# A change to a kernel

A Trainium2 kernel in raw Bass. Each change is traced through the code before it is run; then its result is given, and at the end why.

## The inputs

From the reference program:

~~~python
kernel_name = 'mk_gnn_resnorm_d2_gnn_r8_8c7efd'
~~~

The reference program's inputs, by name, type and shape:

~~~text
x: float32 [6250, 160]
src: int32 [200000]
dst: int32 [200000]
edge_attr_4: float32 [200000, 4]
edge_attr_8: float32 [200000, 8]
node_vec1: float32 [6250, 1]
L0_gnn_W_sc_s: float32 [64, 64]
L0_gnn_W_sc_v: float32 [32, 32]
L0_gnn_W1_s: float32 [64, 64]
L0_gnn_W1_v: float32 [32, 32]
L0_gnn_W2_s: float32 [96, 64]
L0_gnn_W2_v: float32 [96, 32]
L0_gnn_W3: float32 [96, 1]
L0_gnn_fcW1: float32 [8, 64]
L0_gnn_fcW2: float32 [64, 192]
L1_gnn_W1: float32 [64, 64]
L1_gnn_W2: float32 [32, 64]
L1_gnn_W3: float32 [64, 32]
L1_gnn_W4: float32 [32, 32]
L1_gnn_W5: float32 [32, 32]
L1_gnn_Ws: float32 [64, 64]
L1_gnn_Wv: float32 [32, 32]
~~~

## The kernel

This version passes the check below. Parts that the changes do not touch are left out, as marked.

~~~python
from contextlib import ExitStack
import numpy as np
import concourse.bass as bass
from concourse import mybir
ALU = mybir.AluOpType
ACT = mybir.ActivationFunctionType
F32 = mybir.dt.float32
I32 = mybir.dt.int32
BF16 = mybir.dt.bfloat16
AX = mybir.AxisListType
P = 128
NODES, EDGES = 6250, 200000
MUL0, MUL1 = 64, 32
D = MUL0 + 3 * MUL1
NY = 4
RAD, HID = 8, 64
WNUM = 2 * MUL0 + 2 * MUL1
CH = 7
CHUNK = CH * P
NCH = -(-EDGES // CHUNK)
RING = 4
assert NCH % RING == 0
TILES = NCH * CH
EPAD = TILES * P
WIN = P // NY
REAL_TILES = -(-EDGES // P)
LAST_ROWS = EDGES - (REAL_TILES - 1) * P
FRONT = (CH + 1) // 2
SPAN = FRONT * P
G = 7
NT = -(-NODES // P)
NG = NT // G
PAIRS = [(a, b) for b in range(3) for a in range(3)]
TERMS = len(PAIRS) - 1
K_HALF = TERMS * RAD
assert 2 * K_HALF <= P
STEP_EDGES = RING * CHUNK
SUB = RAD * STEP_EDGES // P
XT_RING = 3
assert NG * G == NT and NG % XT_RING == 1
LOOPS = NCH // RING
ROW = NY * D
BLOCKS = ROW // P
PIECE = 512
TOTAL_ROWS = (LOOPS - 1) * PIECE
BATCH = 5
EARLY = 2
LATE = TOTAL_ROWS // PIECE - EARLY * BATCH
LATE_STEPS = -(-LATE // RING)
EARLY_NODES = EARLY * BATCH * PIECE // NY
assert TOTAL_ROWS >= (NODES + WIN) * NY
PROD = 2 * D
OUTS = (1 + D, D)
INV3, INV6 = 1 / np.sqrt(3.0), 1 / np.sqrt(6.0)
MIX = 1 / np.sqrt(MUL0 + MUL1)
C1 = np.sqrt(3.0 / (MUL0 + 2 * MUL1))
LIN_S, LIN_V = 1 / np.sqrt(MUL0), 1 / np.sqrt(MUL1)
NEIGHBORS = 10.0
EPS = 1e-5
TURN = 2 * np.pi
TURN_HI = 6.28125
TURN_MID = float(np.float32(TURN - TURN_HI))
TURN_LO = float(TURN - TURN_HI - TURN_MID)
ROUND = 1.5 * 2.0**23
PI_IN = 3.1415925
def split_in_three(nc, dve, value, rest, parts):
    nc.vector.tensor_copy(parts[:, 0, :], value)
    dve.drain()
    nc.vector.tensor_tensor(rest, value, parts[:, 0, :], ALU.subtract)
    dve.drain()
    nc.vector.tensor_copy(parts[:, 1, :], rest)
    dve.drain()
    nc.vector.tensor_tensor(rest, rest, parts[:, 1, :], ALU.subtract)
    dve.drain()
    return nc.vector.tensor_copy(parts[:, 2, :], rest)
def store_parts(eng, keep, i, b, parts, stored):
    eng.dma_start(keep["radial_parts"].rearrange("(l a p j) -> l p a j", a=3, p=P, j=SUB)[
        bass.ds(i * 3 + b, 1)].rearrange("l p a j -> (l p) a j"), parts).then_inc(stored, 16)
def load_and_embed(nc, io, keep):
    with ExitStack() as ctx:
        def sb(name, shape, dt=F32):
            return ctx.enter_context(nc.sbuf_tensor(name, shape, dt))
        def sem(name):
            return ctx.enter_context(nc.semaphore(name))
# ... lines 85 to 101 left out
        banks = ctx.enter_context(nc.psum_tensor("embed_banks", [P, G, 512], F32))
# ... lines 103 to 127 left out
        def _(sp):
            def load_columns(g):
                h, cols = g % XT_RING, slice(g * (G * P), (g + 1) * (G * P))
                sp.dma_start(xt_a[:, h, :], io["x_t"][0:P, cols]).then_inc(xt_in[h], 16)
                sp.dma_start(xt_b[:, h, :], io["x_t"][P:D, cols]).then_inc(xt_in[h], 16)
            def clear(k):
                rows = keep["total0"][k * (BATCH * PIECE):(k + 1) * (BATCH * PIECE), :]
                sp.dma_start(rows.rearrange("(k p r) f -> p k (r f)", p=P, r=PIECE // P),
                             keep["zeros"][:].unsqueeze(1).broadcast_to([P, BATCH, PIECE // P * D])
                             ).then_inc(keep["early_zeros"], 16)
            sp.dma_start(embed_a[:], io["embed_a"]).then_inc(embed_in, 16)
            sp.dma_start(embed_b[:], io["embed_b"]).then_inc(embed_in, 16)
            load_columns(0)
            sp.dma_start(keep["attr"][:], io["attr"]).then_inc(attr_in, 16)
            load_columns(1)
            load_columns(2)
            for name, place in weights:
                sp.dma_start(place[:], io[name]).then_inc(weights_in, 16)
            for i in range(2):
                sp.dma_start(raw[:, i * SUB:(i + 1) * SUB], io["radial"][i]).then_inc(raw_in, 16)
            for g in range(XT_RING, NG):
                sp.wait_ge(embedded, (g - XT_RING + 1) * G)
                load_columns(g)
            sp.wait_ge(split, 1)
            for i in range(2):
                for b in range(3):
                    store_parts(sp, keep, i, b, parts[:, :, i * SUB:(i + 1) * SUB], parts_stored)
            sp.wait_ge(zeros_made, 1)
            clear(0)
            sp.wait_ge(rows_stored, 16 * NG)
            for k in range(1, EARLY):
                clear(k)
            sp.dma_start(keep["y"][:, TILES // 2:, :], io["y"][:, TILES // 2:, :]).then_inc(keep["y_in"], 16)
            sp.wait_ge(parts_stored, 32 * 3)
        @block.tensor
        def _(pe):
            pe.wait_ge(embed_scaled, 2)
            def embed_group(g, i, h):
                pe.wait_ge(xt_in[h], i * 32 + 32)
                for t in range(G):
                    pe.wait_ge(self_out, g * G + (t + 1))
                    out = banks[:, t, 0:2 * D].rearrange("p (a f) -> p a f", a=2)
                    cols = slice(t * P, t * P + P)
                    pe.matmul(out[:, :, 0:P], xt_a[:, h, cols], embed_a[:], start=True, stop=True)
                    pe.matmul(out[:, :, P:], xt_b[:, h, cols], embed_b[:], start=True, stop=True).then_inc(embedded, 1)
            with pe.Fori(0, NG // XT_RING) as i:
                for h in range(XT_RING):
                    embed_group(i * XT_RING + h, i, h)
            embed_group(NG - 1, NG // XT_RING, 0)
        @block.scalar
        def _(act):
            act.wait_ge(zeros_made, 1)
            nc.scalar.activation(warm[:], keep["zeros"][:, 0:1], ACT.Copy)
            act.wait_ge(attr_in, 16)
            with act.Fori(0, NG) as g:
                for t in range(G):
                    n = g * G + t
                    act.wait_ge(embedded, n + 1)
                    nc.scalar.activation(keep["rows"][:, bass.ds(n, 1), :].rearrange("p t f -> p (t f)"),
                                         banks[:, t, 0:D], ACT.Copy, scale=keep["attr"][:, bass.ds(n, 1)]
                                         ).then_inc(rows_out, 1)
                act.wait_ge(rows_out, g * G + G)
                act.dma_start(keep["src_table"].rearrange("(t p) f -> p t f", p=P)[:, bass.ds(g * G, G), :],
                              keep["rows"][:, bass.ds(g * G, G), :]).then_inc(rows_stored, 16)
            act.wait_ge(rows_stored, 16 * NG)
        @block.vector
        def _(dve):
# ... lines 195 to 197 left out
            dve.wait_ge(embed_in, 32)
            nc.vector.tensor_scalar(embed_a[0:MUL0], embed_a[0:MUL0], float(LIN_S), None, ALU.mult)
            nc.vector.tensor_scalar(embed_a[MUL0:], embed_a[MUL0:], float(LIN_V), None,
                                    ALU.mult).then_inc(embed_scaled, 1)
            nc.vector.tensor_scalar(embed_b[:], embed_b[:], float(LIN_V), None, ALU.mult).then_inc(embed_scaled, 1)
            dve.wait_ge(chunks_in, 16)
            nc.vector.tensor_reduce(range_rows[:, :, 0], dst_chunks[:], AX.X, ALU.min)
            nc.vector.tensor_reduce(range_rows[:, :, 1], dst_chunks[:], AX.X, ALU.max).then_inc(ranges_made, 1)
            dve.wait_ge(attr_in, 16)
            def take_self(groups):
                with dve.Fori(*groups) as g:
                    for t in range(G):
                        n = g * G + t
                        dve.wait_ge(rows_out, n + 1)
                        nc.vector.tensor_scalar(keep["sc"][:, bass.ds(n, 1), :].rearrange("p t f -> p (t f)"),
                                                banks[:, t, D:2 * D], keep["attr"][:, bass.ds(n, 1)], None,
                                                ALU.mult).then_inc(self_out, 1)
            take_self((0, 2))
# ... lines 216 to 220 left out
            dve.drain()
            nc.vector.tensor_reduce(least[:, 0, 0:LOOPS], keep["first_node"][:].rearrange("p (l r) -> p l r", r=RING),
                                    AX.X, ALU.min)
            reach, at = 1, 0
# ... lines 225 to 232 left out
            dve.drain()
            nc.vector.tensor_copy(keep["ready"][:], least[:, at, 0:LOOPS])
            take_self((3, 4))
            dve.wait_ge(dst_in, 16)
            nc.vector.tensor_copy(keep["dst"][:], dst_int[:])
            take_self((4, 5))
            dve.wait_ge(weights_in, 16 * len(weights))
            nc.vector.tensor_scalar(keep["fc2"][:], keep["fc2"][:], float(1 / np.sqrt(HID)), None, ALU.mult)
            split_in_three(nc, dve, fc1_rows[:], fc1_rest[:], fc1_parts)
            dve.drain()
            nc.vector.tensor_scalar(fc1_rows[:], fc1_parts[:, 0, :], fc1_masks[:, 0:1], None, ALU.mult)
            dve.drain()
            nc.vector.scalar_tensor_tensor(fc1_rows[:], fc1_parts[:, 1, :], fc1_masks[:, 1:2], fc1_rows[:],
# ... lines 246 to 251 left out
            dve.drain()
            nc.vector.tensor_scalar(keep["map0"][:, :, 0:1], keep["map0"][:, :, 0:1], 0.1, None, ALU.mult)
            take_self((5, NG))
        @block.gpsimd
        def _(pool):
            pool.dma_start(dst_chunks[:], io["dst_chunks"]).then_inc(chunks_in, 16)
            pool.dma_start(keep["src"][:], io["src"]).then_inc(src_in, 16)
            pool.dma_start(dst_int[:], io["dst"]).then_inc(dst_in, 16)
            pool.wait_ge(ranges_made, 1)
            pool.dma_start(keep["range_table"].rearrange("a (p q) -> (a p) q", q=4),
                           range_rows[:].rearrange("p a b -> p (a b)")).then_inc(ranges_stored, 16)
            pool.wait_ge(ranges_stored, 16)
            pool.dma_start(keep["ranges"][:], keep["range_table"].broadcast_to([P, 2 * NCH])).then_inc(ranges_in, 16)
            pool.wait_ge(embedded, 3 * G)
            pool.dma_start(keep["y"][:, 0:TILES // 2, :], io["y"][:, 0:TILES // 2, :]).then_inc(y_front_in, 16)
            pool.wait_ge(y_front_in, 16)
            pool.wait_ge(src_in, 16)
            pool.wait_ge(dst_in, 16)
            pool.wait_ge(ranges_in, 16)
def sum_over_edges(nc, io, keep, layer, result=None):
    weighted = layer == 0
    table = keep["src_table"] if weighted else keep["x1_table"]
    total = keep["total0"] if weighted else keep["total1"]
    width = PROD if weighted else D
    with ExitStack() as ctx:
        def sb(name, shape, dt=F32):
            return ctx.enter_context(nc.sbuf_tensor(f"{name}{layer}", shape, dt))
        def sem(name):
            return ctx.enter_context(nc.semaphore(f"{name}{layer}"))
        def psum(name, shape):
            return ctx.enter_context(nc.psum_tensor(f"{name}{layer}", shape, F32))
        gathered = sb("gathered", [P, RING, CH, D])
        spread = sb("spread", [P, 2, CH, P])
        if weighted:
            late_chosen = sb("late_chosen", [P, CH, WIN])
        base = sb("base", [P, 1])
        slab = sb("slab", [P, D])
        sums = sb("sums", [P, ROW])
        turned = sb("turned", [P, ROW])
# ... lines 291 to 297 left out
        if weighted:
            product = sb("product", [P, 2, CH, PROD])
            radial = sb("radial", [2 * K_HALF, 2, SPAN], BF16)
            raw = sb("raw", [P, SUB])
            rest = sb("rest", [P, SUB])
            parts = sb("parts", [P, 3, SUB], BF16)
            hidden = sb("hidden", [2 * HID, SPAN])
            hid_bank = psum("hid_bank", [2 * HID, 512])
            w_banks = psum("w_banks", [P, 4, 512])
            chosen = w_banks[:, 2, 512 - CH * WIN:].rearrange("p (k n) -> p k n", n=WIN)
        else:
            chosen = psum("chosen", [P, 512])[:, 0:CH * WIN].rearrange("p (k n) -> p k n", n=WIN)
            late_chosen = chosen
        rows_in = [sem(f"rows_in_slot{q}_") for q in range(RING)]
        radial_in = [sem("radial_in_even"), sem("radial_in_odd")]
        hid_ready = sem("hid_ready")
        hid_active = sem("hid_active")
        w_ready = sem("w_ready")
        w_used = sem("w_used")
        chunk_summed = sem("chunk_summed")
        spread_ready = sem("spread_ready")
        more_spread = sem("more_spread")
        window_ready = sem("window_ready")
        window_added = sem("window_added")
        slab_in = sem("slab_in")
        slab_stored = sem("slab_stored")
        all_stored = sem("all_stored")
        late_rows_seen = sem("late_rows_seen")
        totals_complete = sem("totals_complete")
        sums_in = sem("sums_in")
        transposed = sem("transposed")
        turned_out = sem("turned_out")
        mapped = sem("mapped")
        results_out = sem("results_out")
        relus_used = sem("relus_used")
        var_ready = sem("var_ready")
        std_ready = sem("std_ready")
        normed = sem("normed")
        result_stored = sem("result_stored")
        late_zeros = sem("late_zeros")
        next_zeros = sem("next_zeros")
        x_in = sem("x_in")
        raw_in = sem("raw_in")
        split = sem("split")
        parts_stored = sem("parts_stored")
        block = ctx.enter_context(nc.Block())
        node_map = keep["map0"] if weighted else keep["map1"]
        outs = OUTS[layer]
        results = map_bank[:, P:P + outs]
        banks_of = [[0, 1], [4, 5], [6], [2, 3]]
        NB = len(banks_of)
        def node_counter(eng, name):
            counter = eng.alloc_register(f"{name}{layer}")
            eng.reg_mov(counter, 0)
            return counter
        def tile_of(eng, counter):
            return eng.snap(counter, min_val=0, max_val=NT - 1)
        def if_ready(eng, i, counter, work):
            ready = eng.value_load(keep["ready"][0:1, bass.ds(i, 1)])
            tile = tile_of(eng, counter)
            with eng.If(ready > tile):
                work(tile)
                eng.reg_add(counter, counter, 1)
        def if_begun(eng, begun, counter, work):
            first, tile = eng.snap(begun), tile_of(eng, counter)
            with eng.If(first > tile):
                work(tile)
                eng.reg_add(counter, counter, 1)
        def over_rest(eng, counter, *works):
            with eng.Fori(tile_of(eng, counter), NT) as tile:
                for work in works:
                    work(tile)
        def over_chunks(eng, step):
            with eng.Fori(0, NCH // RING - 1) as i:
                for h in range(RING):
                    step(i * RING + h, i, h)
            for h in range(RING):
                step(NCH - RING + h, NCH // RING - 1, h)
        def is_last(c, ahead):
            return isinstance(c, int) and c + ahead >= NCH
        def lap(i, h, ring):
            return i * (RING // ring) + (h // ring + 1)
        def bounds(eng, c, addressed=False):
            known = dict(min_val=0, max_val=NODES - 1) if addressed else {}
            lo = eng.value_load(keep["ranges"][0:1, bass.ds(c * 2, 1)], **known)
            hi = eng.value_load(keep["ranges"][0:1, bass.ds(c * 2 + 1, 1)], **known)
            return lo, hi
        def rows_landed(c, i, h):
            if isinstance(c, int) and c == NCH - 1:
                return 16 * ((lap(i, h, RING) - 1) * CH + REAL_TILES - (NCH - 1) * CH)
            return lap(i, h, RING) * (16 * CH)
        @block.gpsimd
        def _(pool):
            for c in range(NCH):
                h = c % RING
                if c >= RING:
                    if weighted:
                        pool.wait_ge(w_used, (c - RING + 1) * NB)
                    else:
                        pool.wait_ge(chunk_summed, c - RING + 1)
                for k in range(min(CH, REAL_TILES - c * CH)):
                    t = c * CH + k
                    rows = P if t < REAL_TILES - 1 else LAST_ROWS
                    pool.indirect_dma_start(
                        gathered[0:rows, h, k, :], None, table,
                        bass.IndirectOffsetOnAxis(keep["src"][0:rows, t:t + 1], axis=0),
                    ).then_inc(rows_in[h], 16)
        @block.sync
        def _(sp):
            passes = sp.alloc_register(f"sp_passes{layer}")
            sp.reg_mov(passes, 0)
            if weighted:
                sp.wait_ge(keep["early_zeros"], 16 * EARLY)
            sp.dma_start(slab[:], total[0:P, :]).then_inc(slab_stored, 16)
            begun = node_counter(sp, "sp_begun")
            def load_node(tile):
                n = sp.snap(passes)
                sp.wait_ge(slab_stored, n * 16 + 16)
                sp.sem_inc(totals_complete, 1)
                sp.wait_ge(transposed, tile + 1)
                sp.dma_start(sums[:], total[0:NT * P * NY, :].rearrange("(t p d) f -> t p (d f)", p=P, d=NY)[
                    bass.ds(tile, 1)].rearrange("t p f -> p (t f)")).then_inc(sums_in, 16)
            cleared = sp.alloc_register(f"sp_cleared{layer}")
            sp.reg_mov(cleared, 0)
            def clear(piece):
                sp.dma_start(total[bass.ds((piece + EARLY * BATCH) * PIECE, PIECE), :].rearrange(
                    "(p r) f -> p (r f)", p=P), keep["zeros"][:]).then_inc(late_zeros, 16)
            def next_piece():
                return sp.snap(cleared, min_val=0, max_val=LATE - 1)
            def add_windows(c, early=False):
                lo, hi = bounds(sp, c, addressed=True)
                if early:
                    with sp.If(sp.snap(cleared) < LATE):
                        clear(next_piece())
                        sp.reg_add(cleared, cleared, 1)
                    with sp.If(hi >= EARLY_NODES - WIN):
                        with sp.If(sp.snap(cleared) < LATE):
                            with sp.Fori(next_piece(), LATE) as piece:
                                clear(piece)
                            sp.reg_mov(cleared, LATE)
                        sp.wait_ge(late_zeros, 16 * LATE)
                        sp.sem_inc(late_rows_seen, 1)
                with sp.Fori(lo, hi + 1, WIN) as base:
                    n = sp.snap(passes)
                    rows = total[bass.ds(base * NY, P), :]
                    sp.wait_ge(slab_stored, n * 16 + 16)
                    sp.dma_start(slab[:], rows).then_inc(slab_in, 16)
                    sp.wait_ge(window_added, n + 2)
                    sp.dma_start(rows, slab[:]).then_inc(slab_stored, 16)
                    sp.reg_add(passes, passes, 1)
            def loop_step(i, early=False):
                if_ready(sp, i, begun, load_node)
                for h in range(RING):
                    add_windows(i * RING + h, early)
            if weighted:
                with sp.Fori(0, LATE_STEPS) as i:
                    loop_step(i, early=True)
                sp.wait_ge(late_zeros, 16 * LATE)
            with sp.Fori(LATE_STEPS if weighted else 0, LOOPS) as i:
                loop_step(i)
            over_rest(sp, begun, load_node)
            n = sp.snap(passes)
            sp.wait_ge(slab_stored, n * 16 + 16)
            sp.sem_inc(all_stored, 1)
        @block.tensor
        def _(pe):
            def make_hidden(c, i, h):
                pe.wait_ge(radial_in[h % 2], lap(i, h, 2) * 16)
                if not (isinstance(c, int) and c == 0):
                    pe.wait_ge(hid_active, c)
                pe.matmul(hid_bank[:, 0:SPAN], keep["fc1"][:], radial[:, h % 2, :],
                          start=True, stop=True).then_inc(hid_ready, 1)
            def make_weights(c):
                pe.wait_ge(hid_active, c + 1)
                for banks, tiles in (((0, 1), (0, 4, 1, 5)), ((2, 3), (6, 2, 3))):
                    if not (isinstance(c, int) and c == 0):
                        pe.wait_ge(w_used, (c - 1) * NB + (banks[1] + 1))
                    for k in tiles:
                        b = next(b for b in banks if k in banks_of[b])
                        j = banks_of[b].index(k)
                        part = slice(0, HID) if k < FRONT else slice(HID, 2 * HID)
                        at = k % FRONT * P
                        mm = pe.matmul(w_banks[:, b, j * WNUM:(j + 1) * WNUM], hidden[part, at:at + P],
                                       keep["fc2"][part, :], start=True, stop=True)
                        if k == banks_of[b][-1]:
                            mm.then_inc(w_ready, 1)
            passes = pe.alloc_register(f"pe_passes{layer}")
            extra = pe.alloc_register(f"pe_extra{layer}")
            pe.reg_mov(passes, 0)
            pe.reg_mov(extra, 0)
            def sum_window(h, n, made, count):
                pe.wait_ge(window_added, n + 1)
                pe.wait_ge(made, count)
                for k in range(CH):
                    mm = pe.matmul(window[:, 0:width], spread[:, h % 2, k, :],
                                   product[:, h % 2, k, :] if weighted else gathered[:, h, k, :],
                                   start=(k == 0), stop=(k == CH - 1))
                mm.then_inc(window_ready, 1)
                pe.reg_add(passes, passes, 1)
            def sum_windows(c, i, h):
                if not weighted:
                    pe.wait_ge(rows_in[h], rows_landed(c, i, h))
                if weighted:
                    sum_window(h, pe.snap(passes), w_used, (c + 1) * NB)
                else:
                    sum_window(h, pe.snap(passes), spread_ready, c + 1)
                lo, hi = bounds(pe, c)
                with pe.If(hi - lo >= WIN):
                    with pe.Fori(lo + WIN, hi + 1, WIN):
                        sum_window(h, pe.snap(passes), more_spread, pe.snap(extra) + 1)
                        pe.reg_add(extra, extra, 1)
            def turn_node(tile):
                pe.wait_ge(sums_in, tile * 16 + 16)
                pe.wait_ge(results_out, tile + 1)
                for k in range(BLOCKS):
                    out = turn_bank[:, k * P:(k + 1) * P] if k < BLOCKS - 1 else map_bank[:, 0:P]
                    mm = pe.transpose(out, sums[:, k * P:(k + 1) * P], keep["identity"][:])
                mm.then_inc(transposed, 1)
            def map_node(tile):
                pe.wait_ge(turned_out, tile + 1)
                for k in range(BLOCKS):
                    mm = pe.matmul(results, turned[:, k * P:(k + 1) * P], node_map[:, k, :],
                                   start=(k == 0), stop=(k == BLOCKS - 1))
                mm.then_inc(mapped, 1)
            begun, done = node_counter(pe, "pe_begun"), node_counter(pe, "pe_done")
            pe.sem_inc(transposed, 1)
            if weighted:
                make_hidden(0, 0, 0)
                make_weights(0)
                make_hidden(1, 0, 1)
            def step(c, i, h):
                if weighted and not is_last(c, 1):
                    make_weights(c + 1)
                if weighted and not is_last(c, 2):
                    make_hidden(c + 2, i, h + 2)
                sum_windows(c, i, h)
                if h == 1:
                    if_ready(pe, i, begun, turn_node)
                if h == 2:
                    if_begun(pe, begun, done, map_node)
            over_chunks(pe, step)
            over_rest(pe, begun, turn_node, map_node)
        @block.scalar
        def _(act):
            def turn_out(tile):
                act.wait_ge(transposed, tile + 2)
                nc.scalar.copy(turned[:, 0:512], turn_bank[:])
                nc.scalar.copy(turned[:, 512:], map_bank[:, 0:P]).then_inc(turned_out, 1)
            def take_results(tile):
                act.wait_ge(mapped, tile + 1)
                if weighted:
                    nc.scalar.copy(keep["rows"][:, bass.ds(tile, 1), :].rearrange("p t f -> p (t f)"), results[:, 1:])
                    nc.scalar.copy(keep["angle"][:, bass.ds(tile, 1)], results[:, 0:1]).then_inc(results_out, 1)
                else:
                    act.wait_ge(relus_used, tile + 1)
                    nc.scalar.activation(relus[:], results, ACT.Relu).then_inc(results_out, 1)
            begun, done = node_counter(act, "act_begun"), node_counter(act, "act_done")
            act.sem_inc(results_out, 1)
            if not weighted:
                closed = node_counter(act, "act_closed")
                def close_node(tile):
                    act.wait_ge(var_ready, tile + 1)
                    nc.scalar.activation(norm[:, 1:2], norm[:, 0:1], ACT.Sqrt).then_inc(std_ready, 1)
                    act.wait_ge(normed, tile + 1)
                    act.dma_start(result.rearrange("(t p) f -> p t f", p=P)[:, bass.ds(tile, 1), :],
                                  keep["rows"][:, bass.ds(tile, 1), :]).then_inc(result_stored, 16)
                def finish_nodes(c, i, h):
                    if h == 1:
                        if_ready(act, i, begun, turn_out)
                    if h == 2:
                        if_begun(act, begun, done, take_results)
                    if h == 3:
                        if_begun(act, begun, closed, close_node)
                over_chunks(act, finish_nodes)
                over_rest(act, begun, turn_out, take_results, close_node)
                act.wait_ge(result_stored, 16 * NT)
                return
            def load_radial(i, h):
                i, h = i + h // RING, h % RING
                if h == 0 and not isinstance(i, int):
                    act.wait_ge(parts_stored, i * 48)
                at = i * (len(PAIRS) * RAD * STEP_EDGES) + h * CHUNK
                rows = keep["radial_parts"][bass.ds(at, K_HALF * STEP_EDGES)].rearrange("(k e) -> k e", e=STEP_EDGES)
                act.dma_start(radial[:, h % 2, :],
                              rows[:, 0:2 * SPAN].rearrange("k (b e) -> b k e", b=2)).then_inc(radial_in[h % 2], 16)
            load_radial(0, 0)
            load_radial(0, 1)
            def activate(c, i, h):
                if not (isinstance(c, int) and c == 0):
                    act.wait_ge(w_ready, c * NB)
                act.wait_ge(hid_ready, c + 1)
                nc.scalar.activation(hidden[:], hid_bank[:, 0:SPAN], ACT.Silu,
                                     scale=float(1 / np.sqrt(RAD))).then_inc(hid_active, 1)
                if not is_last(c, 2):
                    load_radial(i, h + 2)
            def loop_step(i, group=None):
                if group is not None:
                    act.dma_start(keep["x"][:, bass.ds(group * G, G), :],
                                  io["x"][:, bass.ds(group * G, G), :]).then_inc(x_in, 16)
                act.dma_start(raw[:], io["radial"].rearrange("l p j -> p l j")[:, bass.ds(i + 2, 1), :].rearrange(
                    "p l j -> p (l j)")).then_inc(raw_in, 16)
                for h in range(1, RING + 1):
                    activate(i * RING + h, i, h)
                    if h == 2:
                        act.dma_start(keep["total1"][bass.ds(i * PIECE, PIECE), :].rearrange("(p r) f -> p (r f)", p=P),
                                      keep["zeros"][:]).then_inc(next_zeros, 16)
                    if h == 2:
                        act.wait_ge(split, i + 1)
                    if h >= 2:
                        store_parts(act, keep, i + 2, h - 2, parts[:], parts_stored)
                    if h == 3:
                        if_ready(act, i, begun, turn_out)
                    if h == 4:
                        if_begun(act, begun, done, take_results)
            activate(0, 0, 0)
            with act.Fori(0, NG) as i:
                loop_step(i, group=i)
            with act.Fori(NG, LOOPS - 1) as i:
                loop_step(i)
            act.wait_ge(parts_stored, 48 * LOOPS)
            for h in range(1, RING):
                activate(NCH - RING + h, LOOPS - 1, h)
            if_ready(act, LOOPS - 1, begun, turn_out)
            if_begun(act, begun, done, take_results)
            over_rest(act, begun, turn_out, take_results)
            act.wait_ge(next_zeros, 16 * (LOOPS - 1))
            act.wait_ge(x_in, 16 * NG)
        @block.vector
        def _(dve):
            passes = dve.alloc_register(f"dve_passes{layer}")
            dve.reg_mov(passes, 0)
            def weigh(c, i, h):
                slot, half = h % RING, h % 2
                dve.wait_ge(rows_in[slot], rows_landed(c, i, h))
                for b, tiles in enumerate(banks_of):
# ... lines 633 to 649 left out
            def make_spread(c, h, first, place):
                dve.drain()
                nc.vector.scalar_tensor_tensor(
                    place, keep["dst"][:, bass.ds(c * CH, CH)].unsqueeze(2).broadcast_to([P, CH, WIN]), first,
                    keep["window_nodes"][:].unsqueeze(1).broadcast_to([P, CH, WIN]), ALU.subtract, ALU.is_equal)
                dve.drain()
                return nc.vector.tensor_tensor(
                    spread[:, h % 2, :, :].rearrange("p k (n d) -> p k n d", d=NY),
                    place.unsqueeze(3).broadcast_to([P, CH, WIN, NY]),
                    keep["y"][:, bass.ds(c * CH, CH), :].unsqueeze(2).broadcast_to([P, CH, WIN, NY]),
                    ALU.mult)
            def first_spread(c, h):
                made = make_spread(c, h, keep["first_node"][:, bass.ds(c, 1)], chosen)
                made.then_inc(w_used if weighted else spread_ready, 1)
            def add_window(n):
                dve.wait_ge(slab_in, n * 16 + 16)
                dve.wait_ge(window_ready, n + 1)
                if not weighted:
                    nc.vector.tensor_tensor(slab[:], window[:, 0:D], slab[:], ALU.add).then_inc(window_added, 1)
                else:
                    nc.vector.scalar_tensor_tensor(slab[:], window[:, 0:D], keep["harmonic_mask"][:, 0:1],
                                                   slab[:], ALU.mult, ALU.add)
                    dve.drain()
                    nc.vector.scalar_tensor_tensor(slab[:], window[:, D:PROD], keep["harmonic_mask"][:, 1:2],
                                                   slab[:], ALU.mult, ALU.add).then_inc(window_added, 1)
                dve.reg_add(passes, passes, 1)
            def sum_windows(c, h):
                lo, hi = bounds(dve, c)
                add_window(dve.snap(passes))
                with dve.If(hi - lo >= WIN):
                    nc.vector.tensor_copy(base[:], keep["first_node"][:, bass.ds(c, 1)])
                    with dve.Fori(lo + WIN, hi + 1, WIN):
                        n = dve.snap(passes)
                        dve.drain()
                        nc.vector.tensor_scalar(base[:], base[:], float(WIN), None, ALU.add)
                        dve.drain()
                        make_spread(c, h, base[:], late_chosen[:]).then_inc(more_spread, 1)
                        add_window(n)
                dve.sem_inc(chunk_summed, 1)
            if weighted:
                dve.wait_ge(keep["y_in"], 16)
            dve.sem_inc(window_added, 1)
            if weighted:
                dve.sem_inc(parts_stored, 48)
                weigh(0, 0, 0)
            first_spread(0, 0)
            def normalise_node(tile):
                row = keep["rows"][:, bass.ds(tile, 1), :].rearrange("p t f -> p (t f)")
                dve.wait_ge(results_out, tile + 2)
                nc.vector.scalar_tensor_tensor(row, row, 2.0, relus[:], ALU.mult, ALU.add).then_inc(relus_used, 1)
# ... lines 700 to 703 left out
                dve.drain()
                nc.vector.tensor_scalar(norm[:, 0:1], moments[:, 1:2], EPS, None, ALU.add).then_inc(var_ready, 1)
                dve.wait_ge(std_ready, tile + 1)
                nc.vector.reciprocal(norm[:, 2:3], norm[:, 1:2])
# ... lines 708 to 711 left out
            def step(c, i, h):
                if not is_last(c, 1):
                    if weighted:
                        weigh(c + 1, i, h + 1)
                    first_spread(c + 1, h + 1)
                sum_windows(c, h)
                if weighted and h == 0 and not is_last(c, RING):
                    dve.wait_ge(raw_in, i * 16 + 16)
                    dve.wait_ge(parts_stored, i * 48 + 48)
                    split_in_three(nc, dve, raw[:], rest[:], parts).then_inc(split, 1)
                if not weighted and h == 3:
                    if_ready(dve, i, begun, normalise_node)
            if not weighted:
                begun = node_counter(dve, "dve_begun")
                dve.sem_inc(relus_used, 1)
            over_chunks(dve, step)
            if not weighted:
                over_rest(dve, begun, normalise_node)
def close_layer_0(nc, io, keep):
    with ExitStack() as ctx:
        def sb(name, shape, dt=F32):
            return ctx.enter_context(nc.sbuf_tensor(name, shape, dt))
        def sem(name):
            return ctx.enter_context(nc.semaphore(name))
        x = keep["x"]
        ang = sb("ang", [P, NT])
        turns = sb("turns", [P, NT])
        below = sb("below", [P, NT])
        angles = sb("angles", [P, 2, NT])
        sines = sb("sines", [P, 2, NT])
        sine_attr = sb("sine_attr", [P, NT])
        stats6 = sb("row_stats6", [P, G, 6])
        stats2 = sb("row_stats2", [P, G, 2])
        stats = sb("row_stats", [P, NT, 2])
        norm = sb("row_norm", [P, 4, NT])
        mid_s = sb("mid_s", [MUL0, ROW])
        mid_v = sb("mid_v", [MUL1, 3, ROW])
# ... lines 749 to 752 left out
        mix_banks = ctx.enter_context(nc.psum_tensor("mix_banks", [P, 2, 512], F32))
# ... lines 754 to 764 left out
        def row(place, n):
            return place[:, bass.ds(n, 1), :].rearrange("p t f -> p (t f)")
        def rows_of(place, g):
            return place[:, bass.ds(g * G, G), :].rearrange("p t f -> p (t f)")
        @block.sync
        def _(sp):
            for place, name in ((mid_s, "mid_s"), (mid_v, "mid_v"), (end_s, "end_s"), (end_v, "end_v"),
                                (map1_scale, "map1_scale")):
                sp.dma_start(place[:], io[name]).then_inc(mids_in, 16)
            with sp.Fori(0, NG) as g:
                sp.wait_ge(normed, g + 1)
                sp.dma_start(keep["x1_table"].rearrange("(t p) f -> p t f", p=P)[:, bass.ds(g * G, G), :],
                             keep["rows"][:, bass.ds(g * G, G), :]).then_inc(x1_stored, 16)
            sp.wait_ge(x1_stored, 16 * NG)
        @block.tensor
        def _(pe):
            pe.wait_ge(mids_in, 16 * 5)
            for k in range(BLOCKS):
                cols = slice(k * P, (k + 1) * P)
                pe.matmul(mix_banks[:, 0, k * MUL0:(k + 1) * MUL0], mid_s[:, cols], end_s[:], start=True, stop=True)
                for c in range(3):
                    at = (k * 3 + c) * MUL1
                    mm = pe.matmul(mix_banks[:, 1, at:at + MUL1], mid_v[:, c, cols], end_v[:], start=True, stop=True)
            mm.then_inc(mixed, 1)
        @block.scalar
        def _(act):
            act.wait_ge(angles_ready, 1)
            nc.scalar.activation(sines[:], angles[:], ACT.Sin).then_inc(sines_ready, 1)
            nc.scalar.activation(warm[:], keep["zeros"][:, 0:1], ACT.Sqrt)
            def root(g):
                act.wait_ge(var_ready, g + 1)
                at = bass.ds(g * G, G)
                nc.scalar.activation(norm[:, 1, at], norm[:, 0, at], ACT.Sqrt).then_inc(std_ready, 1)
            def normalise(g):
                act.wait_ge(shift_ready, g + 1)
                for t in range(G):
                    n = g * G + t
                    ins = nc.scalar.activation(row(keep["rows"], n), row(keep["rows"], n), ACT.Identity,
                                               bias=norm[:, 3, bass.ds(n, 1)], scale=norm[:, 2, bass.ds(n, 1)])
                ins.then_inc(normed, 1)
            def weigh_self(g):
                for t in range(G):
                    n = g * G + t
                    ins = nc.scalar.activation(row(keep["sc"], n), row(keep["sc"], n), ACT.Copy,
                                               scale=sines[:, 1, bass.ds(n, 1)])
                ins.then_inc(self_weighted, 1)
            act.wait_ge(sines_ready, 1)
            weigh_self(0)
            with act.Fori(0, NG - 1) as g:
                weigh_self(g + 1)
                root(g)
                normalise(g)
            root(NG - 1)
            normalise(NG - 1)
        @block.vector
        def _(dve):
# ... lines 821 to 824 left out
            dve.drain()
            vv.tensor_scalar(turns[:], turns[:], -ROUND, None, ALU.add)
            for part in (TURN_HI, TURN_MID, TURN_LO):
                dve.drain()
                vv.scalar_tensor_tensor(ang[:], turns[:], -part, ang[:], ALU.mult, ALU.add)
            dve.drain()
            vv.tensor_scalar(below[:], ang[:], float(np.pi / 2), float(-TURN), ALU.is_gt, ALU.mult)
            vv.tensor_scalar(angles[:, 1, :], ang[:], float(np.pi / 2), None, ALU.add)
            vv.tensor_scalar(angles[:, 0, :], ang[:], PI_IN, -PI_IN, ALU.min, ALU.max)
            dve.drain()
# ... lines 835 to 841 left out
            def add(g):
                for t in range(G):
                    n = g * G + t
                    vv.scalar_tensor_tensor(row(keep["rows"], n), row(keep["rows"], n), sine_attr[:, bass.ds(n, 1)],
                                            row(x, n), ALU.mult, ALU.add)
                dve.drain()
                dve.wait_ge(self_weighted, g + 1)
                vv.tensor_tensor(rows_of(keep["rows"], g), rows_of(keep["rows"], g), rows_of(keep["sc"], g), ALU.add)
                dve.drain()
            def take_stats(g):
                for t in range(G):
                    vv.bn_stats(stats6[:, t, :], row(keep["rows"], g * G + t))
                dve.drain()
                for t in range(G):
                    vv.bn_aggr(stats2[:, t, :], stats6[:, t, :])
                dve.drain()
                at = bass.ds(g * G, G)
                vv.tensor_copy(stats[:, at, :], stats2[:])
                vv.tensor_scalar(norm[:, 0, at], stats2[:, :, 1], EPS, None, ALU.add).then_inc(var_ready, 1)
            def make_shift(g):
                at = bass.ds(g * G, G)
                dve.wait_ge(std_ready, g + 1)
                vv.reciprocal(norm[:, 2, at], norm[:, 1, at])
                dve.drain()
                vv.scalar_tensor_tensor(norm[:, 3, at], stats[:, at, 0], -1.0, norm[:, 2, at],
                                        ALU.mult, ALU.mult).then_inc(shift_ready, 1)
            add(0)
            take_stats(0)
            with dve.Fori(0, NG - 1) as g:
                add(g + 1)
                make_shift(g)
# ... lines 873 to 881 left out
def build(nc, io, out):
    with ExitStack() as ctx:
        def sb(name, shape, dt=F32):
            return ctx.enter_context(nc.sbuf_tensor(name, shape, dt))
        keep = {
            "rows": sb("rows", [P, NT, D]),
            "sc": sb("self_rows", [P, NT, D]),
            "x": sb("x_rows", [P, NT, D]),
            "angle": sb("angle", [P, NT]),
            "attr": sb("node_attr", [P, NT]),
            "src": sb("edge_src", [P, TILES + CH], I32),
            "dst": sb("edge_dst", [P, TILES]),
            "y": sb("edge_y", [P, TILES, NY]),
            "ranges": sb("ranges", [P, 2 * NCH], I32),
            "first_node": sb("first_node", [P, NCH]),
            "ready": sb("ready", [P, LOOPS], I32),
            "fc1": sb("fc1", [2 * K_HALF, 2 * HID], BF16),
            "fc2": sb("fc2", [2 * HID, WNUM]),
            "map0": sb("map0", [P, BLOCKS, OUTS[0]]),
            "map1": sb("map1", [P, BLOCKS, OUTS[1]]),
            "window_nodes": sb("window_nodes", [P, WIN]),
            "identity": sb("identity", [P, P]),
            "harmonic_mask": sb("harmonic_mask", [P, 2]),
            "zeros": sb("zeros", [P, PIECE // P * D]),
            "y_in": ctx.enter_context(nc.semaphore("y_in")),
            "early_zeros": ctx.enter_context(nc.semaphore("early_zeros")),
            "radial_parts": nc.dram_tensor("radial_parts", ((LOOPS + 1) * len(PAIRS) * P * SUB,), BF16,
                                           kind="Internal").ap(),
            "src_table": nc.dram_tensor("src_table", (NT * P, D), F32, kind="Internal").ap(),
            "x1_table": nc.dram_tensor("x1_table", (NT * P, D), F32, kind="Internal").ap(),
            "total0": nc.dram_tensor("total0", (TOTAL_ROWS, D), F32, kind="Internal").ap(),
            "total1": nc.dram_tensor("total1", (TOTAL_ROWS, D), F32, kind="Internal").ap(),
            "range_table": nc.dram_tensor("range_table", (1, 2 * NCH), I32, kind="Internal").ap(),
# ... lines 915 to 919 left out
def kernel(**inputs):
    import numpy as np
    import concourse.bacc as bacc
    from concourse.bass_utils import run_bass_kernel_spmd
    f = {name: np.asarray(a) for name, a in inputs.items()}
    def by_node(a):
        full = np.zeros((NT * P, a.shape[1]), a.dtype)
        full[:NODES] = a
        return np.ascontiguousarray(full.reshape(NT, P, -1).transpose(1, 0, 2))
    def by_edge(a, fill=0):
        full = np.full((EPAD, a.shape[1]), fill, a.dtype)
        full[:EDGES] = a
        return full
    def in_tiles(a):
        return np.ascontiguousarray(a.reshape(TILES, P, -1).transpose(1, 0, 2))
    def by_component(a):
        v = a[:, MUL0:].reshape(len(a), MUL1, 3).transpose(0, 2, 1)
        return np.concatenate([a[:, :MUL0], v.reshape(len(a), 3 * MUL1)], axis=1)
    def scalars(d):
        return slice(d * D, d * D + MUL0)
    def vectors(d, c):
        at = d * D + MUL0 + c * MUL1
        return slice(at, at + MUL1)
    def in_blocks(a):
        return np.ascontiguousarray(a.reshape(BLOCKS, P, -1).transpose(1, 0, 2))
    x, y = by_component(f["x"]), f["edge_attr_4"]
    x_t = np.zeros((D, NT * P), x.dtype)
    x_t[:, :NODES] = x.T
    embed = np.zeros((D, 2, D), x.dtype)
# ... lines 949 to 977 left out
    for half in range(2):
        fc1_rows[half, :, half] = np.tile(f["L0_gnn_fcW1"], (TERMS, 1))
# ... lines 980 to 982 left out
    radial[:LOOPS] = by_edge(f["edge_attr_8"]).T.reshape(RAD, LOOPS, P // RAD, SUB).transpose(1, 0, 2, 3).reshape(
        LOOPS, P, SUB)
    dst = by_edge(f["dst"].astype(np.int32)[:, None], f["dst"][-1])
    arrays = {
        "x": by_node(x),
        "x_t": x_t,
        "attr": by_node(f["node_vec1"])[:, :, 0].copy(),
        "src": np.pad(in_tiles(by_edge(f["src"].astype(np.int32)[:, None]))[:, :, 0], ((0, 0), (0, CH))),
        "dst": in_tiles(dst)[:, :, 0].copy(),
        "dst_chunks": dst.reshape(NCH // 2, 2, CHUNK),
# ... lines 993 to 1005 left out
        "end_v": np.ascontiguousarray(f["L1_gnn_Wv"]),
        "window_nodes": np.broadcast_to(np.arange(WIN, dtype=np.float32), (P, WIN)).copy(),
        "identity": np.eye(P, dtype=np.float32),
        "harmonic_mask": np.stack([np.arange(P) % NY == 0, np.arange(P) % NY != 0], axis=1).astype(np.float32),
    }
    nc = bacc.Bacc("TRN2", target_bir_lowering=False, num_devices=1)
    io = {name: nc.dram_tensor(f"in_{name}", a.shape, mybir.dt.from_np(a.dtype), kind="ExternalInput").ap()
          for name, a in arrays.items()}
    out = nc.dram_tensor("out_rows", (NT * P, D), F32, kind="ExternalOutput").ap()
    build(nc, io, out)
    run = run_bass_kernel_spmd(nc, [{f"in_{name}": a for name, a in arrays.items()}], core_ids=[0])
    rows = run.results[0]["out_rows"][:NODES]
    v = rows[:, MUL0:].reshape(NODES, 3, MUL1).transpose(0, 2, 1)
    return np.concatenate([rows[:, :MUL0], v.reshape(NODES, 3 * MUL1)], axis=1)
~~~

## The check

Each version is built for the chip and then run in the instruction-level simulator with its race detector on. The run must end, and the outputs must be finite and agree with the reference within bounds. A version can fail by a data race, a semaphore race, a deadlock, NaN or inf, wrong values, a read of memory that it has not written, or a refusal by the build. The simulator fills memory that was never written with NaN and refuses most reads of bytes that still belong to an earlier tile. The race detector takes semaphore waits and drains, with what follows from them, as order. Queue order serves between TensorE's matmuls and transposes, except in the row-tile case below; on another engine it does not order a compute instruction's write after an earlier compute instruction's read, whatever the distance. It also counts as data races, when nothing orders them, two engines on one PSUM bank and 32-partition quadrant, reads included; two matmuls from different row tiles of one tiling mode into one bank and quadrant; and two Pool instructions in which different Q7 cores both read or both write the same 16 partitions, the cores being counted from each operand's start partition. A wait on an engine's compute instruction covers its earlier compute instructions. Most reads of SBUF or PSUM bytes last written under another tensor's name are refused, padding included.

## Change 1, to the kernel above

~~~diff
--- before.py
+++ after.py
@@ -411,8 +411,6 @@
             sp.dma_start(slab[:], total[0:P, :]).then_inc(slab_stored, 16)
             begun = node_counter(sp, "sp_begun")
             def load_node(tile):
-                n = sp.snap(passes)
-                sp.wait_ge(slab_stored, n * 16 + 16)
                 sp.sem_inc(totals_complete, 1)
                 sp.wait_ge(transposed, tile + 1)
                 sp.dma_start(sums[:], total[0:NT * P * NY, :].rearrange("(t p d) f -> t p (d f)", p=P, d=NY)[
@@ -424,12 +422,19 @@
                     "(p r) f -> p (r f)", p=P), keep["zeros"][:]).then_inc(late_zeros, 16)
             def next_piece():
                 return sp.snap(cleared, min_val=0, max_val=LATE - 1)
-            def add_windows(c, early=False):
+            def add_window(base, behind_load=None):
+                n = sp.snap(passes)
+                rows = total[bass.ds(base * NY, P), :]
+                sp.wait_ge(slab_stored, n * 16 + 16)
+                sp.dma_start(slab[:], rows).then_inc(slab_in, 16)
+                if behind_load is not None:
+                    behind_load()
+                sp.wait_ge(window_added, n + 2)
+                sp.dma_start(rows, slab[:]).then_inc(slab_stored, 16)
+                sp.reg_add(passes, passes, 1)
+            def add_windows(c, h, i, early=False):
                 lo, hi = bounds(sp, c, addressed=True)
                 if early:
-                    with sp.If(sp.snap(cleared) < LATE):
-                        clear(next_piece())
-                        sp.reg_add(cleared, cleared, 1)
                     with sp.If(hi >= EARLY_NODES - WIN):
                         with sp.If(sp.snap(cleared) < LATE):
                             with sp.Fori(next_piece(), LATE) as piece:
@@ -437,27 +442,28 @@
                             sp.reg_mov(cleared, LATE)
                         sp.wait_ge(late_zeros, 16 * LATE)
                         sp.sem_inc(late_rows_seen, 1)
-                with sp.Fori(lo, hi + 1, WIN) as base:
-                    n = sp.snap(passes)
-                    rows = total[bass.ds(base * NY, P), :]
-                    sp.wait_ge(slab_stored, n * 16 + 16)
-                    sp.dma_start(slab[:], rows).then_inc(slab_in, 16)
-                    sp.wait_ge(window_added, n + 2)
-                    sp.dma_start(rows, slab[:]).then_inc(slab_stored, 16)
-                    sp.reg_add(passes, passes, 1)
+                def behind_load():
+                    if h == 0:
+                        if_ready(sp, i, begun, load_node)
+                    if early:
+                        with sp.If(sp.snap(cleared) < LATE):
+                            clear(next_piece())
+                            sp.reg_add(cleared, cleared, 1)
+                add_window(lo, behind_load)
+                with sp.Fori(lo + WIN, hi + 1, WIN) as base:
+                    add_window(base)
             def loop_step(i, early=False):
-                if_ready(sp, i, begun, load_node)
                 for h in range(RING):
-                    add_windows(i * RING + h, early)
+                    add_windows(i * RING + h, h, i, early)
             if weighted:
                 with sp.Fori(0, LATE_STEPS) as i:
                     loop_step(i, early=True)
                 sp.wait_ge(late_zeros, 16 * LATE)
             with sp.Fori(LATE_STEPS if weighted else 0, LOOPS) as i:
                 loop_step(i)
-            over_rest(sp, begun, load_node)
             n = sp.snap(passes)
             sp.wait_ge(slab_stored, n * 16 + 16)
+            over_rest(sp, begun, load_node)
             sp.sem_inc(all_stored, 1)
         @block.tensor
         def _(pe):
~~~

### Trace

1. The diff, hunk by hunk, all on the SP queue in `sum_over_edges`.
 - `load_node` loses its `slab_stored` wait. It touches `total`, `sums`, `sums_in`, `transposed`, `totals_complete`.
 - The window body becomes `add_window(base, behind_load)`, with a hook between slab load and `window_added` wait. It touches `slab`, `slab_in`, `slab_stored`, `passes`.
 - The one-piece `clear` leaves the head of `add_windows` for the hook. It touches `total` rows, `late_zeros`, `cleared`.
 - The first window runs outside the loop; the rest run under `sp.Fori(lo + WIN, hi + 1, WIN)`.
 - `if_ready(sp, i, begun, load_node)` moves from the loop head into the hook at `h == 0`.
 - The final `slab_stored` wait moves ahead of `over_rest`.

2. Constants. CHUNK = 896, NCH = 224, LOOPS = 56, TOTAL_ROWS = 55*512 = 28160, LATE = 55 - 10 = 45, LATE_STEPS = 12, EARLY_NODES = 1280, NT = 49, WIN = 32.

3. Does `load_node` still see completed stores? In the hook, `sp.wait_ge(slab_stored, n * 16 + 16)` has already run with the same `passes`, because `reg_add` follows the final store. For n = 0 the threshold is 16, the initial slab DMA. For n = 5 it is 96, the initial DMA and five stores. Only one store is outstanding at a time, so full increments imply landed data, as the Trainium skill on DMA states for completion semaphores. The removed wait has an equal one just in front. In `over_rest`, the moved wait reads final `passes` = N and needs 16N + 16, all stores. Node loads do not change `passes`, so one wait suffices for all remaining tiles.

4. Does the current window overlap the loaded tile? The slab load only reads `total`. Its store follows the `sums` DMA without a `sums_in` wait, so the two could be in flight together. `ready > tile` guards the load. `ready` starts from minima of `first_node`; the lines making it a suffix minimum in tiles are partly left out. Later stores also followed this load unwaited in the earlier order, and the guard uses the same i and the same set of chunks from 4i onward. With lo at least (tile+1)*128, the store begins at row (tile+1)*512, exactly past the tile's last row. The move adds no store to that set.

5. Can the hook's wait close a cycle? `load_node(tile)` waits `transposed >= tile + 1`. PE starts it at 1, so tile 0 passes immediately. For tile 5 at step i, value 6 needs `turn_node(4)`, which PE executes at h = 1 of an earlier step. That transpose needs `sums_in` for tile 4, issued by SP in that earlier step, and `results_out` 5, from `take_results(3)` earlier still. PE's windows up to chunk 4i-1 have all been served by SP. No part requires the store of chunk 4i. The slab load of 4i is already issued, so DVE can even add that window while SP waits. PE's `turn_node(tile)` comes after chunk 4i+1's first window work: SP issues the sums load in chunk 4i, before that. No cycle.

6. `sums` reuse: the same `transposed` wait stands before the DMA into `sums`. `totals_complete` is incremented by SP and has no printed waiter; its move cannot satisfy a wait early among the lines shown.

7. Clears. Chunk c formerly checked the boundary after c+1 pieces; now after c. Chunk 0 clears piece 0 after the slab load; chunk 20 clears piece 20; chunk 44 clears piece 44, making 45; chunks 45 to 47 clear none. If `hi >= 1248` first occurs at chunk 30, `Fori(30, 45)` clears 15 pieces, `cleared` becomes 45, and the wait for 16*45 = 720 is met. The hook then skips. If it never occurs early, 48 chunks still issue 45 clears before `sp.wait_ge(late_zeros, 16 * LATE)`. No path waits short of 45 issued DMAs.

8. Can an unwaited clear meet a window? Late pieces start at row 5120. With hi <= 1247, the last base is at most 1247 and its rows end before 1247*4 + 128 = 5116. Disjoint. Can `load_node` read an uncleared late tile? Tile 10 requires lo at least 1408, hence hi >= 1248 in this chunk, and the boundary wait now runs before the load. Tile 9 ends at row 5120. This order is at least as strong as before.

9. Window counts. With lo = 100, hi = 127: one `add_window(lo)`, then `Fori(132, 128, 32)`. With hi = 140: bases 100 and 132, then 164 exceeds the limit. PE and DVE do the first unconditionally and the rest under `If(hi - lo >= WIN)`. hi = lo + 32 gives two windows on all three. Since hi >= lo, the old loop always took the first trip too.

10. Does the SP loop handle an empty range? PE and DVE place the same loop inside an `If`; SP does not. About 28 nodes fall in a chunk, so an empty range is common. Were `Fori` to run its body before testing, SP would do two passes where DVE does one, and would finally hang on `window_added`. The printed lines do not define `Fori`, and the Trainium skill does not say. The DVE guard also skips a copy, and PE's may only save loop setup. Taken as a range loop, zero trips occur; this stays an open risk, not a finding.

11. Bounds and value lifetime. base = lo is at most 6249, so rows end by 6249*4 + 128 = 25124. Even a conservative lo + WIN bound gives 6281*4 + 128 = 25252, below 28160. `n`, `rows` and `lo` are formed before the hook's conditionals and the hook changes only `begun` and `cleared`. `next_piece()` snaps after the `If`, below 45. Layer 1 passes `early=False`, and i, h reach the hook of each chunk correctly as direct arguments.

12. Slab accesses. The hook never touches `slab`. The load follows the previous store's wait; the store follows `window_added >= n + 2`, which includes DVE's initial 1 and n + 1 additions. Counts are unchanged.

13. Weighing. The riskiest moved access is the `sums` load from `total` beside an active slab pass; `sp.wait_ge(slab_stored, n * 16 + 16)` ahead of the slab load and the `ready` guard close it. The clear is closed by the 5116-against-5120 bound. The unguarded empty loop is the remaining doubt. The forecast is a pass.

Verdict before the run: it passes the check (chance of passing: 79 in 100).

### Result

The version deadlocked.

~~~text
DeadlockException: Deadlock detected!
simulate(): machine quiescent with 10 timeline(s) still parked — deadlock:
  Core 0: PE waits for SP, SP waits for DVE, DVE waits for PE.
  The program has branches, so an instruction said to be still to come may never run.
  Core 0: PE is stuck at I-6817 (RegisterAlu, just before kernel.py:520): sums_in0 (Sem144) is 0 and must be >= 16. SP I-5765 (DMACopy, kernel.py:416) adds 16 on each pass of its loop, and SP is stuck in that loop at I-5920; 2 more instructions would add to it.
  Core 0: SP is stuck at I-5920 (DMACopy, kernel.py:433): window_added0 (Sem138) is 11 and must be >= 12. DVE I-7835 (TensorScalarPtr, kernel.py:679) adds 1 on each pass of its loop, and DVE is stuck in that loop at I-8032; 15 more instructions would add to it.
  Core 0: DVE is stuck at I-8032 (TensorTensor, kernel.py:642): w_ready0 (Sem132) is 44 and must be >= 45. PE I-6629 (Matmult, kernel.py:486) adds 1 on each pass of its loop, and PE is stuck in that loop at I-6817; 27 more instructions would add to it.
  Core 0: ACT is stuck at I-7454 (TensorCopy, kernel.py:550): transposed0 (Sem145) is 1 and must
~~~

## Trying a fix

Step 10's open risk is the fault. DVE, wanting `w_ready0` 45, has served chunks 0 to 9 with ten windows; SP's 12 is n = 10, reached in chunk 5 at two passes each. PE's 16 needs chunk 8's `sums` load. SP needs the peers' guard.

~~~diff
--- before.py
+++ after.py
@@ -451,6 +451,7 @@
                             sp.reg_add(cleared, cleared, 1)
                 add_window(lo, behind_load)
-                with sp.Fori(lo + WIN, hi + 1, WIN) as base:
-                    add_window(base)
+                with sp.If(hi - lo >= WIN):
+                    with sp.Fori(lo + WIN, hi + 1, WIN) as base:
+                        add_window(base)
             def loop_step(i, early=False):
                 for h in range(RING):
~~~

With the guard, SP makes one pass for a chunk whose `hi - lo` is below 32 and enters the loop only where PE and DVE do, so `passes` agrees and chunk 8 reaches its `sums` load. The new branch touches no semaphore. What remains is a fault hidden so far: the `sums` load beside the slab pass, the moved clears near row 5120, or layer 1. Steps 3, 5 and 8 speak against these, so a pass is likely. Chance of passing: 90 in 100.

The patched version passed the check.

The run confirms that the empty range caused the deadlock: guarding it alone lets the whole check pass. The patched version was not run on a chip. This cures the fault and gives up nothing: node load and clear stay behind the first slab load. `with eng.Fori(tile_of(eng, counter), NT) as tile:` in `over_rest` has no guard either; it is likely never empty, though the lines that compute `ready` are partly left out.

## Why change 1 failed

The deciding rule is that `Fori` runs its body once before it tests, so a runtime range that turns out empty, like this one, still costs one trip. It follows from the pass counts in the message and fits the guards that stand in the code around loops whose range can be empty.

Before the change SP used `with sp.Fori(lo, hi + 1, WIN) as base:`. Since hi >= lo, that range always held its first trip, and no guard was needed. A chip running the failing program would likely hang too, as its semaphore waits are equally unmet (not run).

The trace in hindsight. Step 10 asked the right question and even predicted the hang on `window_added`, then assumed range-loop behaviour: "Taken as a range loop, zero trips occur". Step 9 had already entered `Fori(132, 128, 32)` as no trip, step 5 concluded "No cycle", and step 12 wrote "Counts are unchanged"; all three fall with that assumption.

The printed code pointed the other way. PE and DVE wrap the same range in `with pe.If(hi - lo >= WIN):` and `with dve.If(hi - lo >= WIN):`. On SP itself, `with sp.Fori(next_piece(), LATE) as piece:` sits under `sp.If(sp.snap(cleared) < LATE)`. Step 10 explained the DVE guard by the copy it skips and PE's by loop setup, and did not weigh SP's own guard. The change created a loop that is often empty and has none.

Step 8's bound falls too. In a one-window chunk with lo up to 1247, the extra trip has its base up to 1279 and its rows end as far as 1279*4 + 128 = 5244, past row 5120 where the unwaited late clears begin. "Disjoint" therefore held only for zero trips, which the patched version restores. The checks of `slab_stored`, of the number of clears issued and of the waits ahead of the node load stand.

To carry over. When a change leaves a runtime `Fori` whose range can be empty, as by peeling off its first trip, check whether an `If` guards it; without one, count a trip for the empty range and compare the semaphore totals and the bytes accessed.
